# A change to a kernel

A Trainium2 kernel in raw Bass. Each change is traced through the code before it is run; then its result is given, and at the end why.

## The inputs

From the reference program:

~~~python
kernel_name = 'mk_gnn_preln_d2_gnn_r8_a7d9f8'
~~~

The reference program's inputs, by name, type and shape:

~~~text
x: float32 [12500, 32]
src: int32 [400000]
dst: int32 [400000]
edge_attr_16: float32 [400000, 16]
edge_weight: float32 [400000]
L0_gnn_W_bond: float32 [16, 1024]
L0_gnn_b_bond: float32 [1024]
L0_gnn_W_ih: float32 [96, 32]
L0_gnn_W_hh: float32 [96, 32]
L0_gnn_b_ih: float32 [96]
L0_gnn_b_hh: float32 [96]
~~~

## The kernel

This version passes the check below. Parts that the changes do not touch are left out, as marked.

~~~python
from contextlib import ExitStack
import concourse.bass as bass
from concourse import mybir
F32 = mybir.dt.float32
BF16 = mybir.dt.bfloat16
I32 = mybir.dt.int32
ALU = mybir.AluOpType
ACT = mybir.ActivationFunctionType
AX = mybir.AxisListType
P = 128
STEPS = 4
CH = 4
# ... lines 13 to 15 left out
J1 = 25
# ... lines 17 to 28 left out
    def __init__(self, engine, sem, base=0):
        self.engine, self.sem, self.base, self.n = engine, sem, base, 0
# ... lines 31 to 34 left out
def pairs(engine, total, body):
    with engine.Fori(0, total // 2) as i:
        body(i * 2, 0, i)
        body(i * 2 + 1, 1, i)
    if total % 2:
        body(total - 1, 0, total // 2)
def pairs_after_first(engine, total, body):
    body(0, 0, 0, True)
    if total > 2:
        with engine.Fori(0, (total - 1) // 2) as i:
            body(i * 2 + 1, 1, i, False)
            body(i * 2 + 2, 0, i + 1, False)
    if total % 2 == 0:
        body(total - 1, 1, total // 2 - 1, False)
def gnn_program(nc, x, src, dst, attr, weight, w_bond, b_bond, w_ih, w_hh, b_ih, b_hh, out):
    N, D = x.shape
    E = src.shape[0]
    KA = attr.shape[1]
    assert D == 32 and KA == 16 and E % (P * J1) == 0
    HB = up(N, P) // P
# ... lines 55 to 57 left out
    IT1 = T1 // J1
# ... lines 59 to 67 left out
    NT = J3 * CPT
    NGR = IT3 // GI
    GW = GI * NT
    assert T3 * P < BIG and T2 * P < BIG and HB <= P and HB * D <= 7 * 512 and NT == P and T2 % 4 == 0
    r3 = nc.dram_tensor("edges_by_node", [T3 * P, W3], F32).ap()
    m2 = nc.dram_tensor("messages_by_bucket", [T2 * P, D + 1], F32).ap()
    st = nc.dram_tensor("chunk_sums", [NCH, D], F32).ap()
    ht = nc.dram_tensor("h_table", [HG * P, D], F32).ap()
# ... lines 76 to 81 stand in the diff
            return outer.enter_context(nc.semaphore(name))
        def alloc(stack):
            def sb(name, shape, dt=F32):
                return stack.enter_context(nc.sbuf_tensor(name, shape, dt))
            def pb(name, shape, dt=F32):
                return stack.enter_context(nc.psum_tensor(name, shape, dt))
            return sb, pb
        sb, _ = alloc(outer)
        iota_b = sb("iota_b", [P, P], BF16)
        iota1_b = sb("iota1_b", [P, P], BF16)
        iota1_f = sb("iota1_f", [P, P])
        part_f = sb("part_f", [P, 1])
        ident_f = sb("ident_f", [P, P])
        ident_b = sb("ident_b", [P, P], BF16)
        after_b = sb("after_b", [P, P], BF16)
        rest_b = sb("rest_b", [P, P], BF16)
        before_f = sb("before_f", [P, P])
        before_b = sb("before_b", [P, P], BF16)
        ones_f = sb("ones_f", [P, P])
        minus2 = sb("minus2", [P, 1])
        ones_b = sb("ones_b", [P, P], BF16)
# ... lines 103 to 113 left out
        def hold(engine):
            engine.sem_inc(s_seen, 1)
# ... lines 116 to 120 left out
        with ExitStack() as sort:
            sb, pb = alloc(sort)
            lo_s = sb("lo_s", [P, IT1 + 1, J1], BF16)
            hi_s = sb("hi_s", [P, IT1 + 1, J1], BF16)
            lo_d = sb("lo_d", [P, IT1 + 1, J1], BF16)
            hi_d = sb("hi_d", [P, IT1 + 1, J1], BF16)
            groups = [(a, a + JG) for a in range(0, J1, JG)]
            def onehots(eng, out, key, width):
                n = out.shape[1]
                return eng.tensor_tensor(out, iota_b[:, 0:width].unsqueeze(1).broadcast_to([P, n, width]),
                                         key.unsqueeze(2).broadcast_to([P, n, width]), ALU.is_equal)
# ... lines 132 to 137 stand in the diff
            s_zero = sem("zeros_made")
            s_fill = sem("tables_cleared")
            s_oh_v = sem("onehots_by_vector")
            s_oh_a = sem("onehots_by_scalar")
# ... lines 142 to 144 left out
            with ExitStack() as c1:
                sb, pb = alloc(c1)
                oh_s = [sb(f"oh_s{b}", [P, J1, P], BF16) for b in range(2)]
                oh_hs = [sb(f"oh_hs{b}", [P, J1, HB], BF16) for b in range(2)]
                oh_hd = [sb(f"oh_hd{b}", [P, J1, HB], BF16) for b in range(2)]
                oh_d = [sb(f"oh_d{b}", [P, J1, P], BF16) for b in range(2)]
                dist = sb("distance", [P, J1, P], BF16)
                key_v = [sb(f"key_v{b}", [P, 3, J1], BF16) for b in range(2)]
# ... lines 153 to 158 stand in the diff
                iota_i = sb("iota_i", [P, P], I32)
                part_i = sb("part_i", [P, 1], I32)
                pnode_s = pb("pnode_s", [P, P])
                pnode_d = pb("pnode_d", [P, P])
                block = c1.enter_context(nc.Block())
                @block.sync
                def _(sp):
# ... lines 166 to 171 stand in the diff
                        flat = table.rearrange("(p a) w -> p (a w)", p=P)
                        for at in range(0, flat.shape[1], 3200):
                            m = min(3200, flat.shape[1] - at)
                            sp.dma_start(flat[:, at:at + m], zeros[:, 0:m]).then_inc(s_fill, 16)
# ... lines 176 to 181 stand in the diff
                    pool.iota(part_i[:], [[1, 1]], base=0, channel_multiplier=1).then_inc(s_iota, 1)
                    pool.memset(zeros[:], 0.0).then_inc(s_iota, 1)
                    pool.memset(one_fill[:], 1.0).then_inc(s_iota, 1)
                    pool.wait_ge(s_iota, 4)
                    pool.sem_inc(s_zero, 1)
                @block.vector
                def _(dve):
# ... lines 189 to 191 left out
                    ch(dve.tensor_copy(iota_b[:], iota_i[:]))
                    ch(dve.tensor_copy(part_f[:], part_i[:]))
                    ch(dve.tensor_scalar(iota1_f[:], iota_f[:], 1.0, None, ALU.add))
                    ch(dve.tensor_scalar(ident_f[:], iota_f[:], part_f[:, 0:1], None, ALU.is_equal))
                    ch(dve.tensor_copy(ident_b[:], ident_f[:]))
                    ch(dve.tensor_scalar(before_f[:], iota_f[:], part_f[:, 0:1], None, ALU.is_gt))
                    ch(dve.tensor_copy(before_b[:], before_f[:]))
                    ch(dve.tensor_scalar(after_b[:], iota_f[:], part_f[:, 0:1], None, ALU.is_lt))
                    ch(dve.tensor_scalar(rest_b[:], iota_f[:], part_f[:, 0:1], None, ALU.is_le))
                    ch(dve.memset(ones_f[:], 1.0))
                    ch(dve.memset(minus2[:], -2.0))
                    ch(dve.memset(zrow[:], 0.0))
                    ch(dve.memset(oh_s[1][:, 0, :], 0.0))
                    dve.sem_inc(s_const, 1)
                    for keys in (lo_s, hi_s, lo_d, hi_d):
                        ch(dve.memset(keys[:, IT1], 0.0))
                    for n, (hi, lo) in enumerate(((hi_s, lo_s), (hi_d, lo_d))):
                        dve.wait_ge(s_keys, 16 * (n + 1))
                        ch(dve.tensor_scalar(tmp_i[:], key_i[:], 7, None, ALU.logical_shift_right))
# ... lines 211 to 216 stand in the diff
                        dve.wait_ge(s_cnt, it + 1)
                        st_ = Chain(dve, s_cv, it * 3 + base)
                        for k, key in enumerate((lo_s, hi_s, hi_d)):
                            st_(dve.tensor_copy(key_v[b][:, k, :], of(key, it)))
                        onehots(dve, oh_s[b][:], key_v[b][:, 0, :], P)
                        onehots(dve, oh_hs[b][:], key_v[b][:, 1, :], HB)
                        onehots(dve, oh_hd[b][:], key_v[b][:, 2, :], HB).then_inc(s_oh_v, 1)
                    pairs(dve, IT1, build)
                    ch.n += 3 * IT1
                    dve.wait_ge(s_cnt, IT1 + 2)
# ... lines 227 to 230 left out
                def _(act):
                    act.wait_ge(s_split, 2)
                    def build(it, b, i):
                        act.wait_ge(s_cnt, it + 1)
                        act.mul(neg[b][:], of(lo_d, it), -1.0).then_inc(s_neg, 1)
                        act.wait_ge(s_neg, it + 1)
                        act.wait_ge(s_oh_a, it)
                        for u in range(J1):
                            last = act.activation(dist[:, u, :], iota_b[:], ACT.Abs, bias=neg[b][:, u:u + 1], scale=1.0)
                        last.then_inc(s_dist, 1)
                        act.wait_ge(s_dist, it + 1)
                        act.activation(oh_d[b][:], dist[:], ACT.Relu, bias=ones_f[:, 0:1], scale=-1.0).then_inc(s_oh_a, 1)
                    pairs(act, IT1, build)
                @block.tensor
                def _(pe):
# ... lines 246 to 249 left out
                    def count(it, b, i):
                        pe.wait_ge(s_oh_v, it + 1)
                        pe.wait_ge(s_oh_a, it + 1)
                        for u in range(J1):
                            pe.matmul(pnode_s[:, 0:HB], oh_s[b][:, u, :], oh_hs[b][:, u, :], start=False, stop=False, skip_group_check=True)
                            last = pe.matmul(pnode_d[:, 0:HB], oh_d[b][:, u, :], oh_hd[b][:, u, :], start=False, stop=False, skip_group_check=True)
                        last.then_inc(s_cnt, 1)
# ... lines 257 to 263 left out
            with ExitStack() as c2:
                sb, pb = alloc(c2)
# ... lines 266 to 272 left out
                first = sb("first_chunk", [P, HB])
                colsum = sb("colsum", [P, HB])
                t1 = sb("plan_tmp", [P, HB])
                ps = pb("plan_psum", [P, 512])
# ... lines 277 to 284 left out
                def _(dve):
                    ch = Chain(dve, s_cv, steps_v[0])
                    one = ones_f[:, 0:1].broadcast_to([P, HB])
                    def product(*job):
                        jobs.append(job)
                        dve.sem_inc(s_pv, 1)
# ... lines 291 to 342 left out
                def _(pe):
                    for n, job in enumerate(jobs):
                        pe.wait_ge(s_pv, n + 1)
                        if job[0] == "transpose":
                            pe.transpose(job[1], job[2], ident_f[:]).then_inc(s_pp, 1)
# ... lines 348 to 392 stand in the diff
                place = [sb(f"place{b}", [P, J1], I32) for b in range(2)]
                slot = sb("slot", [P, J1])
# ... lines 395 to 493 stand in the diff
                        act.copy(row[b][:, :, W_WEIGHT], wt[b][:])
                        act.copy(row[b][:, :, W_DST].bitcast(I32), di[b][:])
                        act.add(row[b][:, :, W_LO_D], of(lo_d, it), 1.0).then_inc(s_row, 1)
                    pairs(act, IT1, body)
# ... lines 498 to 529 stand in the diff
                        for q in (2, 3):
                            ch(dve.scalar_tensor_tensor(out=quarter[:], in0=slot[:], scalar=float(q * QS), in1=quarter[:],
                                                        op0=ALU.is_ge, op1=ALU.add))
                        ch(dve.scalar_tensor_tensor(out=si[:], in0=quarter[:], scalar=-float(QS), in1=slot[:],
                                                    op0=ALU.mult, op1=ALU.add))
# ... lines 535 to 545 left out
                    def place_m2_a(ch, b):
                        ch(dve.tensor_copy(si[:], bpos[b][:]))
# ... lines 548 to 551 left out
                        ch(dve.tensor_tensor(ti[:], ti[:], pos, ALU.bitwise_or))
                        ch(dve.tensor_scalar(si[:], si[:], 7 + L2, 7 + L2, ALU.logical_shift_right, ALU.logical_shift_left))
                        dve.tensor_tensor(pos, si[:], ti[:], ALU.bitwise_or).then_inc(s_place, 1)
# ... lines 555 to 592 stand in the diff
                    ch = Chain(dve, s_v3, last * KP + base)
                    for n in range(len(stages)):
                        place_stage(n, ch, last, last % 2, last // 2)
                @block.gpsimd
                def _(pool):
                    for h in range(HB):
                        pool.indirect_dma_start(
                            out=flags, out_offset=bass.IndirectOffsetOnAxis(ap=flag_at[:, h:h + 1], axis=0),
# ... lines 601 to 610 left out
                    pool.wait_ge(s_sc[0], 16 * J1 * ((IT1 + 1) // 2))
                    pool.wait_ge(s_sc[1], 16 * J1 * (IT1 // 2))
                    pool.wait_ge(s_flag, 16 * HB)
        lay = ExitStack()
        with lay:
# ... lines 616 to 631 left out
            def norm_relu(dve, ch, xin, xout, tmp):
# ... lines 633 to 638 left out
                dve.sem_inc(s_sq, 1)
# ... lines 640 to 646 left out
            with ExitStack() as c6:
                sb, pb = alloc(c6)
# ... lines 649 to 683 left out
                def _(dve):
                    ch = Chain(dve, s_cv, steps_v[0])
                    ch(dve.memset(xs[:, FULL:HG, :], 0.0)) if FULL < HG else None
                    dve.sem_inc(s_xz, 1)
                    ch(dve.memset(wx[:], 0.0))
                    dve.sem_inc(s_wz, 1)
# ... lines 690 to 697 left out
                    dve.sem_inc(s_xz, 1)
# ... lines 699 to 735 left out
            GPB = 2
            NB = J3 // GPB
            RING = 4
            KC = K1 * CPT
            with ExitStack() as c7:
                sb, pb = alloc(c7)
# ... lines 742 to 773 left out
                def _(sp):
                    def step(s):
                        def group(n0, ng, b, i, g, past):
                            for j in range(GI):
                                sp.wait_ge(s_a, n0 + j + 1)
                                sp.wait_ge(s_hb, n0 + j + 1)
                                sp.dma_start(rec[j][:], rows3[bass.ds(g * GI + j, 1)].rearrange("a p w -> (a p) w")).then_inc(s_rec[j], 16)
                            sp.wait_ge(s_scan, ng + 1)
                            sp.dma_start(fl[b][:], flag_rows[bass.ds(g, 1)].rearrange("a q c -> (a q) c")
                                         .unsqueeze(1).broadcast_to([NQ, QP, GW])).then_inc(s_fl[b], 16)
# ... lines 784 to 786 left out
                        for q in range(NQ - 1):
                            sp.dma_start(cr[:, q, :], st[QC * (q + 1) - 1:QC * (q + 1), :].broadcast_to([P, D])).then_inc(s_cr, 16)
# ... lines 789 to 796 left out
                def _(pool):
                    def step(s):
# ... lines 799 to 817 left out
                        for g in range(NG):
                            for h in range(g * GB, (g + 1) * GB):
                                pool.indirect_dma_start(
                                    out=sums[:, h, :], out_offset=None, in_=st,
                                    in_offset=bass.IndirectOffsetOnAxis(ap=last_chunk[:, h:h + 1], axis=0)).then_inc(s_g[g], 16)
                    nsteps(pool, step)
                @block.vector
                def _(dve):
# ... lines 826 to 833 left out
                    dve.sem_inc(s_a, GI)
                    dve.sem_inc(s_hb, GI)
                    dve.sem_inc(s_scan, 2)
                    def step(s):
                        def make_a(n, ng, j, b):
                            dve.wait_ge(s_rec[j], ng * 16 + 16)
                            dve.wait_ge(s_t, n * NB + NB)
                            dve.tensor_tensor(am[b][:], rec[j][:, :, 0:K1].unsqueeze(3).broadcast_to([P, J3, K1, CPT]),
                                              mask_ps.unsqueeze(1).unsqueeze(1).broadcast_to([P, J3, K1, CPT]),
                                              ALU.mult).then_inc(s_a, 1)
                        def scan(ng, b, uses):
# ... lines 845 to 848 left out
                            dve.tensor_tensor_scan(sc[b][:], fl[b][:], pm[:, 0:GW],
                                                   sc[1 - b][:, GW - 1:GW], ALU.mult, ALU.add).then_inc(s_scan, 1)
# ... lines 851 to 872 left out
                        def aggregate(g):
# ... lines 874 to 877 left out
                            for q in range(NQ - 1):
                                ch(dve.tensor_tensor(crt[:], cr[:, q, :].unsqueeze(1).broadcast_to([P, GB, D]),
                                                     spans[:, q, c].unsqueeze(2).broadcast_to([P, GB, D]), ALU.mult))
                                add = dve.tensor_tensor(agg, agg, crt[:], ALU.add)
                                if q < NQ - 2:
                                    ch(add)
                                else:
                                    add.then_inc(s_agg, 1)
                                    dve.wait_ge(s_agg, s * NG + g + 1)
                        def update(g):
# ... lines 888 to 891 left out
                            dve.tensor_tensor(tn[:], tn[:], pg[:, 0:GB, 2 * D:3 * D], ALU.add).then_inc(s_pre, 1)
# ... lines 893 to 895 left out
                            dve.tensor_tensor(h, tw[:], tn[:], ALU.add).then_inc(s_new, 1)
# ... lines 897 to 905 left out
                def _(pe):
                    pe.sem_inc(s_t, 2 * NB)
                    pe.sem_inc(s_msg, 2)
                    pe.sem_inc(s_tr, 2)
                    def step(s):
                        def weigh(ng, b, copied, part):
# ... lines 912 to 914 left out
                            for k in range(K1 * part // GI, K1 * (part + 1) // GI):
                                last = pe.matmul(pm[:, 0:GW], wb[:, k, :], ts[b][:, k, :], start=(k == 0), stop=(k == K1 - 1))
                            if part == GI - 1:
                                last.then_inc(s_msg, 1)
                        def turn_scan(ng, b):
# ... lines 920 to 922 left out
                            for t in range(GI):
                                last = pe.transpose(px[:, t, :], sc[b][:, t * NT:(t + 1) * NT], ident_f[:])
                            last.then_inc(s_tr, 1)
                        def group(n0, ng, b, i, g_, past):
                            for j in range(GI):
                                pe.wait_ge(s_a, n0 + (j + GI + 1))
                                pe.wait_ge(s_hb, n0 + (j + GI + 1))
                                for g in range(NB):
# ... lines 931 to 935 left out
                                    for u in range(g * GPB, (g + 1) * GPB):
                                        at = (u - g * GPB) * KC
                                        last = pe.matmul(pt[g % RING][:, at:at + KC], hq[j % 2][:, u, :, :].rearrange("p q d -> p (q d)"),
                                                         am[j % 2][:, u, :, :].rearrange("p k c -> p (k c)"), start=True, stop=True)
                                    last.then_inc(s_t, 1)
# ... lines 941 to 945 left out
                        for g in range(NG):
                            pe.wait_ge(s_agg, s * NG + g + 1)
                            pe.wait_ge(s_ct, s * NG + g)
                            for h in range(GB):
                                last = pe.transpose(pt[h // 4][0:2 * D + 2, (h % 4) * P:(h % 4 + 1) * P],
                                                    cat[:, g * GB + h, :], ident_f[:])
                            last.then_inc(s_catt, 1)
                            pe.wait_ge(s_ct, s * NG + g + 1)
                            pe.wait_ge(s_pre, s * NG + g)
                            for h in range(GB):
                                last = pe.matmul(pg[:, h, :], ct[:, h, :], wx[:], start=True, stop=True)
                            last.then_inc(s_gate, 1)
                    nsteps(pe, step)
                @block.scalar
                def _(act):
                    act.sem_inc(s_ts, RING)
                    act.sem_inc(s_sc, 1)
                    def step(s):
                        def store(ng, b, uses, g_):
                            act.wait_ge(s_tr, ng + 3)
                            act.wait_ge(s_st[b], uses * (16 * GI))
                            act.copy(sct[b][:], px[:]).then_inc(s_sc, 1)
# ... lines 968 to 971 left out
                        def spread_h(n, ng, j):
                            act.wait_ge(s_hg[j], ng * (16 * J3) + 16 * J3)
                            act.wait_ge(s_t, n * NB + NB)
                            for q in range(NQ):
                                k = slice(q * QP, (q + 1) * QP)
                                last = act.copy(hq[j % 2][k, :, q, :], hb[j][k, :, :])
                            last.then_inc(s_hb, 1)
                        def group(n0, ng, b, i, g_, past):
                            act.wait_ge(s_msg, ng + 1)
                            for j in range(GI):
                                spread_h(n0 + j, ng, j)
                                for g in range(NB):
# ... lines 984 to 987 left out
                                    at = j * NT + g * w
# ... lines 989 to 994 left out
                        for g in range(NG):
# ... lines 996 to 998 left out
                            act.copy(ct[:, 4:GB, :], pt[1][0:2 * D + 2, 0:(GB - 4) * P].rearrange("p (h l) -> p h l", l=P)).then_inc(s_ct, 1)
# ... lines 1000 to 1028 left out
            with ExitStack() as c8:
                sb, pb = alloc(c8)
# ... lines 1031 to 1059 left out
                def _(sp):
# ... lines 1061 to 1065 left out
                    def spread(g, b, i):
                        sp.wait_ge(s_gt, g + 1)
                        for j in range(GI):
                            sp.dma_start(gl[b][:, j, :].rearrange("c (q d) -> c q d", d=D),
                                         gx_rows[bass.ds(g * GI + j, 1)].rearrange("a c q d -> (a c) q d")).then_inc(s_gl[b], 16)
                        sp.wait_ge(s_gsc, g + 1)
                        sp.dma_start(fl[b][:], flag_rows[bass.ds(g, 1)].rearrange("a q c -> (a q) c")
                                     .unsqueeze(1).broadcast_to([NQ, QP, GW])).then_inc(s_fl2[b], 16)
                    def rows(g, b, i):
                        for j in range(GI):
                            sp.wait_ge(s_mm, (g * GI + j) * MP + MP)
                            sp.dma_start(rec[j][:], rows3[bass.ds(g * GI + j, 1)].rearrange("a p w -> (a p) w")).then_inc(s_rl[j], 16)
                            if j == 0:
                                sp.wait_ge(s_gst[b], i * (16 * GI) + 16 * GI)
                            sp.dma_start(ge[j][:].rearrange("p u d -> p (u d)"),
                                         gs_chunks[bass.ds(g * GI + j, 1)].rearrange("a k w -> (a k) w")
                                         .unsqueeze(1).broadcast_to([NQ * CPT, CH, J3 * D])).then_inc(s_ge[j], 16)
                    message_groups(sp, spread, rows)
                @block.vector
                def _(dve):
# ... lines 1086 to 1088 left out
                    dve.sem_inc(s_xz2, 1)
# ... lines 1090 to 1096 left out
                    dve.sem_inc(s_sq, 1)
# ... lines 1098 to 1103 left out
                    dve.sem_inc(s_g7, 1)
# ... lines 1105 to 1108 left out
                    dve.sem_inc(s_sv, 1)
# ... lines 1110 to 1156 left out
                def _(pe):
# ... lines 1158 to 1161 left out
                    def spread(g, b, i):
# ... lines 1163 to 1165 left out
                        for j in range(GI):
                            last = pe.transpose(pgt[:, j * NT:(j + 1) * NT], gl[b][:, j, :], ident_f[:])
# ... lines 1168 to 1171 left out
                        for j in range(GI):
                            last = pe.transpose(pgb[:, j, :], gpm[:, j, :], ident_f[:])
# ... lines 1174 to 1202 left out
            with ExitStack() as c9:
                sb, pb = alloc(c9)
# ... lines 1205 to 1227 left out
                def _(dve):
                    dve.memset(zero[:], 0.0).then_inc(s_z8, 1)
                    def build(it, b, i):
                        dve.wait_ge(s_ldn[b], i * 16 + 16)
                        dve.wait_ge(s_sum, it + 1)
                        for u in range(J2):
                            last = dve.tensor_scalar(on[b][:, u, :], iota1_f[:], mr[b][:, u, D:D + 1], None, ALU.is_equal)
                        last.then_inc(s_on, 1)
# ... lines 1236 to 1242 left out
                def _(pe):
# ... lines 1244 to 1247 left out
                    def body(it, b, i):
                        regs = [hi_registers(pe, pack_d, it * G + g) for g in range(G)]
                        pe.wait_ge(s_on, it + 1)
                        for u in range(J2):
                            last = pe.matmul(acc[:, bass.ds(regs[u // 4][u % 4] * D, D)], on[b][:, u, :], mr[b][:, u, 0:D],
                                             start=False, stop=False, skip_group_check=True)
                        last.then_inc(s_sum, 1)
# ... lines 1255 to 1273 left out
~~~

## The check

Each version is built for the chip and then run in the instruction-level simulator with its race detector on. The run must end, and the outputs must be finite and agree with the reference within bounds. A version can fail by a data race, a semaphore race, a deadlock, NaN or inf, wrong values, a read of memory that it has not written, or a refusal by the build. The simulator fills memory that was never written with NaN and refuses most reads of bytes that still belong to an earlier tile.

## Change 1, to the kernel above

~~~diff
--- before.py
+++ after.py
@@ -76,6 +76,8 @@
     gx = nc.dram_tensor("g_by_chunk", [NCH, D], F32).ap()
     gs = nc.dram_tensor("g_of_every_chunk", [NCH, D], F32).ap()
     flags = nc.dram_tensor("carry_flags", [NCH, 1], F32).ap()
+    keys_d = nc.dram_tensor("source_keys", [E], F32).ap()
+    lo_d_s = nc.dram_tensor("source_low_keys", [E], BF16).ap()
     outer = ExitStack()
     with outer:
         def sem(name):
@@ -132,6 +134,7 @@
             def of(keys, it):
                 return keys[:, bass.ds(it, 1), :].rearrange("p a u -> p (a u)")
             s_keys = sem("keys_loaded")
+            s_tab = sem("key_tables_stored")
             s_iota = sem("iotas_made")
             s_const = sem("constants_made")
             s_split = sem("keys_split")
@@ -153,6 +156,7 @@
                 neg = [sb(f"neg_lo_d{b}", [P, J1]) for b in range(2)]
                 key_i = sb("key_i", [P, IT1, J1], I32)
                 tmp_i = sb("tmp_i", [P, IT1, J1], I32)
+                key_fl = sb("key_as_float", [P, IT1, J1])
                 zeros = sb("zeros", [P, 3200])
                 one_fill = sb("one_fill", [P, NCH // P])
                 iota_f = sb("iota_f", [P, P])
@@ -166,6 +170,8 @@
                     sp.dma_start(key_i[:], src.rearrange("(i p u) -> p i u", p=P, u=J1)).then_inc(s_keys, 16)
                     sp.wait_ge(s_split, 1)
                     sp.dma_start(key_i[:], dst.rearrange("(i p u) -> p i u", p=P, u=J1)).then_inc(s_keys, 16)
+                    sp.dma_start(keys_d.rearrange("(i p u) -> p i u", p=P, u=J1), key_fl[:]).then_inc(s_tab, 16)
+                    sp.dma_start(lo_d_s.rearrange("(i p u) -> p i u", p=P, u=J1), lo_s[:, 0:IT1]).then_inc(s_tab, 16)
                     sp.wait_ge(s_zero, 1)
                     n = 0
                     for table in (r3, m2, gx):
@@ -176,6 +182,7 @@
                             n += 1
                     sp.dma_start(flags.rearrange("(p a) w -> p (a w)", p=P), one_fill[:]).then_inc(s_fill, 16)
                     sp.wait_ge(s_fill, 16 * (n + 1))
+                    sp.wait_ge(s_tab, 32)
                 @block.gpsimd
                 def _(pool):
                     pool.iota(iota_i[:], [[1, P]], base=0, channel_multiplier=0).then_inc(s_iota, 1)
@@ -211,6 +218,8 @@
                         ch(dve.tensor_copy(hi[:, 0:IT1], tmp_i[:]))
                         ch(dve.tensor_scalar(tmp_i[:], key_i[:], 127, None, ALU.bitwise_and))
                         ch(dve.tensor_copy(lo[:, 0:IT1], tmp_i[:]))
+                        if n == 0:
+                            ch(dve.tensor_copy(key_fl[:], key_i[:]))
                         dve.sem_inc(s_split, 1)
                     base = steps_v[0] + ch.n
                     def build(it, b, i):
@@ -348,45 +357,53 @@
                         else:
                             pe.matmul(job[0], job[1], job[2], start=True, stop=True).then_inc(s_pp, 1)
             s_ld = [sem(f"edges_loaded{b}") for b in range(2)]
+            s_kr = [sem(f"key_rows_loaded{b}") for b in range(2)]
+            s_lo = [sem(f"low_key_rows_loaded{b}") for b in range(2)]
             s_row = sem("rows_made")
             s_sc = [sem(f"rows_scattered{b}") for b in range(2)]
             s_v3 = sem("place_chain")
             s_flag = sem("flags_scattered")
             s_init = sem("starts_in_psum")
-            s_ob = sem("onehots_built")
+            s_cst = sem("constants_in_psum")
+            s_kv = sem("keys_copied")
+            s_oh = sem("src_onehots_built")
             s_obd = sem("dst_onehots_built")
-            s_nd = sem("dst_keys_negated")
-            s_dd = sem("dst_distances_made")
-            s_kv = sem("keys_copied")
-            s_tp = sem("onehots_transposed")
-            s_ev = sem("transposes_copied")
-            s_same = sem("src_row_in_psum")
+            s_abs = sem("distances_from_low_keys")
+            s_ot = sem("transposed_onehots_built")
+            s_bx = sem("earlier_of_bucket")
+            s_bxr = sem("earlier_of_bucket_read")
+            s_bp = sem("bucket_places_summed")
             s_nf = sem("next_free_copied")
+            s_add = sem("tiles_added")
             s_look = sem("slots_looked_up")
-            s_add = sem("tile_added")
-            s_bx = sem("earlier_of_bucket")
-            s_bxr = sem("bucket_place_read")
-            s_lr = sem("slot_read")
+            s_lr = sem("slots_read")
+            s_lk = sem("slots_summed")
             s_rp = sem("repetitions_counted")
             s_place = sem("places_made")
             with ExitStack() as c3:
                 sb, pb = alloc(c3)
+                S = 5
+                NS = J1 // S
+                BATCHES = ((0, 2), (2, S))
+                NB3 = len(BATCHES)
                 at_ = [sb(f"attr{b}", [P, J1, KA]) for b in range(2)]
                 wt = [sb(f"weight{b}", [P, J1]) for b in range(2)]
                 di = [sb(f"dst{b}", [P, J1], I32) for b in range(2)]
                 row = [sb(f"row{b}", [P, J1, W3]) for b in range(2)]
-                key_v = [sb(f"key3_{b}", [P, 2, J1], BF16) for b in range(2)]
-                key_f = [sb(f"key3_f{b}", [P, 3, J1]) for b in range(2)]
-                key_t = [sb(f"key_t{b}", [2 * J1, P], BF16) for b in range(2)]
-                row_of = sb("row_of", [2 * J1, J1, P], BF16)
-                negd = [sb(f"neg_hi_d{b}", [P, J1]) for b in range(2)]
-                distd = [sb(f"distance3_{b}", [P, HB], BF16) for b in range(2)]
+                key_v = [sb(f"key3_{b}", [P, 3, J1], BF16) for b in range(2)]
+                key_f = [sb(f"key3_f{b}", [P, J1]) for b in range(2)]
+                key_row = [sb(f"key_row{b}", [P, P * J1]) for b in range(2)]
+                lo_row = [sb(f"low_key_row{b}", [P, P * J1], BF16) for b in range(2)]
+                dist3 = [sb(f"distance3_{b}", [P, S, P], BF16) for b in range(2)]
+                ot_f = [sb(f"ot_f{b}", [P, J1, P]) for b in range(2)]
                 o_lo = [sb(f"o_lo{b}", [P, J1, P], BF16) for b in range(2)]
                 o_hi = [sb(f"o_hi{b}", [P, J1, HB], BF16) for b in range(2)]
-                o_bd = [sb(f"o_bd{b}", [P, J1, HB], BF16) for b in range(2)]
-                ot_f = [sb(f"ot_f{b}", [P, P]) for b in range(2)]
-                nfs = [sb(f"next_free{b}", [P, HB]) for b in range(2)]
-                junk = sb("junk", [P, HB])
+                o_bd = sb("o_bd", [P, 2 * J1 + S, HB], BF16)
+                neg_part = sb("neg_part", [P, 1])
+                nfs = [sb(f"next_free{k}", [P, HB]) for k in range(NB3)]
+                junk = sb("junk", [P, 3, P], BF16)
+                prod_b = sb("earlier_times_bucket", [P, S, HB])
+                prod_l = sb("slots_times_bucket", [P, S, HB])
                 rep_ = [sb(f"repetitions{b}", [P, J1]) for b in range(2)]
                 look = [sb(f"looked_up{b}", [P, J1]) for b in range(2)]
                 bpos = [sb(f"bucket_place{b}", [P, J1]) for b in range(2)]
@@ -395,99 +412,107 @@
                 quarter = sb("quarter", [P, J1])
                 si = sb("slot_i", [P, J1], I32)
                 ti = sb("slot_t", [P, J1], I32)
-                ptp = [pb(f"ptp{b}", [P, 8, P], BF16) for b in range(2)]
-                psame = [pb(f"psame{b}", [P, 512]) for b in range(2)]
-                plook = [pb(f"plook{b}", [P, 512]) for b in range(2)]
+                plook = [pb(f"plook{k}", [P, 512]) for k in range(2)]
+                pcon = pb("constants_psum", [P, 4, P])
                 nextf = pb("nextf", [P, 512])
                 nextb = pb("nextb", [P, 512])
                 block = c3.enter_context(nc.Block())
                 LS = QP.bit_length() - 1
                 L3 = J3.bit_length() - 1
                 L2 = J2.bit_length() - 1
-                def ring(b, u):
-                    return (b * J1 + u) % 2
+                EI = P * J1
+                SW = S * HB
+                def bank(ps):
+                    return ps[:, 0:SW].rearrange("p (j h) -> p j h", h=HB)
+                def dst_tiles(first, n):
+                    return o_bd[:, first:first + n, :].rearrange("p j h -> p (j h)")
                 @block.sync
                 def _(sp):
+                    def low_keys(it, b):
+                        sp.wait_ge(s_ot, it * NS + NS)
+                        hold(sp)
+                        sp.dma_start(lo_row[b][:], lo_d_s[bass.ds(it * EI, EI)].unsqueeze(0).broadcast_to([P, EI])).then_inc(s_lo[b], 16)
                     def load(it, b, i):
+                        low_keys(it, b)
+                        e = bass.ds(it * EI, EI)
+                        sp.wait_ge(s_rp, it * NS + NS)
+                        hold(sp)
+                        sp.dma_start(key_row[b][:], keys_d[e].unsqueeze(0).broadcast_to([P, EI])).then_inc(s_kr[b], 16)
                         sp.wait_ge(s_row, it + 1)
-                        e = bass.ds(it * (P * J1), P * J1)
+                        hold(sp)
                         sp.dma_start(at_[b][:], attr[e, :].rearrange("(p u) k -> p u k", p=P)).then_inc(s_ld[b], 16)
                         sp.dma_start(wt[b][:], weight[e].rearrange("(p u) -> p u", p=P)).then_inc(s_ld[b], 16)
                         sp.dma_start(di[b][:], dst[e].rearrange("(p u) -> p u", p=P)).then_inc(s_ld[b], 16)
                     pairs(sp, IT1, load)
+                    sp.wait_ge(s_ot, IT1 * NS + NS)
+                    sp.dma_start(lo_row[IT1 % 2][:], lo_d_s[0:EI].unsqueeze(0).broadcast_to([P, EI])).then_inc(s_lo[IT1 % 2], 16)
+                    sp.wait_ge(s_lo[IT1 % 2], 16 * (IT1 // 2 + 1))
                 @block.tensor
                 def _(pe):
                     pe.matmul(nextf[:, 0:HB], ident_f[:], slots[:], start=True, stop=False, skip_group_check=True)
-                    pe.matmul(nextb[:, 0:HB], ident_f[:], starts[:], start=True, stop=False, skip_group_check=True).then_inc(s_init, 1)
-                    def body(it, b, i):
-                        def turn(u):
-                            k = ring(b, u)
-                            if u <= 1:
-                                pe.wait_ge(s_ob, it * J1 + u + 1)
-                            if u == 0:
+                    for j in range(S):
+                        last = pe.matmul(nextb[:, j * HB:(j + 1) * HB], ident_f[:], starts[:], start=True, stop=False, skip_group_check=True)
+                    last.then_inc(s_init, 1)
+                    def body(it, b, i, first):
+                        for s in range(NS):
+                            t = it * NS + s
+                            at = b * J1 + s * S
+                            if s == 0:
+                                pe.wait_ge(s_obd, it + 1)
+                            if first and s == 0:
+                                for r in range(1, S):
+                                    pe.matmul(nextb[:, r * HB:SW], ones_b[:], dst_tiles(0, S - r), start=False, stop=False, skip_group_check=True)
+                            else:
+                                pe.wait_ge(s_bxr, t)
+                                was = at - S if s or b else 2 * J1 - S
                                 hold(pe)
-                                pe.transpose(ptp[k][0:2 * J1, 1, :], key_v[b][:].rearrange("p a u -> p (a u)"), ident_b[:])
-                            pe.transpose(ptp[k][:, 0, :], o_lo[b][:, u, :], ident_b[:]).then_inc(s_tp, 1)
-                        def rest(u):
-                            pe.wait_ge(s_bxr, it * J1 + u + 1)
-                            pe.matmul(nextb[:, 0:HB], rest_b[:], o_bd[b][:, u, :], start=False, stop=False, skip_group_check=True)
-                        turn(0)
-                        for u in range(J1):
-                            t, k = it * J1 + u, ring(b, u)
-                            if u:
-                                rest(u - 1)
-                            if u == 0:
-                                pe.wait_ge(s_obd, t + 1)
-                            pe.matmul(nextb[:, 0:HB], before_b[:], o_bd[b][:, u, :], start=False, stop=False,
+                                pe.matmul(nextb[:, 0:SW], rest_b[:], dst_tiles(was, S), start=False, stop=False, skip_group_check=True)
+                                for r in range(1, S):
+                                    pe.matmul(nextb[:, 0:SW], ones_b[:], dst_tiles(was + r, S), start=False, stop=False, skip_group_check=True)
+                            pe.matmul(nextb[:, 0:SW], before_b[:], dst_tiles(at, S), start=False, stop=False,
                                       skip_group_check=True).then_inc(s_bx, 1)
-                            if u + 1 < J1:
-                                turn(u + 1)
-                            pe.wait_ge(s_ev, t + 3)
-                            pe.matmul(psame[k][:, 0:P], row_of[:, u, :], key_t[b][:], start=True, stop=True).then_inc(s_same, 1)
-                            pe.wait_ge(s_nf, t + 1)
-                            pe.matmul(nextf[:, 0:HB], o_lo[b][:, u, :], o_hi[b][:, u, :], start=False, stop=False,
-                                      skip_group_check=True).then_inc(s_add, 1)
-                            pe.matmul(plook[k][:, 0:HB], ot_f[k][:], nfs[k][:], start=True, stop=True).then_inc(s_look, 1)
-                        rest(J1 - 1)
-                    pe.sem_inc(s_look, 2)
-                    pairs(pe, IT1, body)
+                            if s == 0:
+                                pe.wait_ge(s_oh, it * 2 + 2)
+                            pe.wait_ge(s_ot, t + 1 + 2 * NS)
+                            for k, (j0, j1) in enumerate(BATCHES):
+                                pe.wait_ge(s_nf, t * NB3 + k + 1)
+                                hold(pe)
+                                for j in range(j0, j1):
+                                    last = pe.matmul(nextf[:, 0:HB], o_lo[b][:, s * S + j, :], o_hi[b][:, s * S + j, :], start=False, stop=False,
+                                                     skip_group_check=True)
+                                last.then_inc(s_add, 1)
+                                if k == 0:
+                                    pe.wait_ge(s_lr, t + 1)
+                                    hold(pe)
+                                for j in range(j0, j1):
+                                    last = pe.matmul(plook[(b + s) % 2][:, j * HB:(j + 1) * HB], ot_f[b][:, s * S + j, :], nfs[k][:],
+                                                     start=True, stop=True, skip_group_check=True)
+                            last.then_inc(s_look, 1)
+                    pairs_after_first(pe, IT1, body)
                 @block.scalar
                 def _(act):
                     act.sem_inc(s_row, 2)
-                    act.sem_inc(s_ev, 2)
+                    act.sem_inc(s_ot, 2 * NS)
+                    act.mul(neg_part[:], part_f[:], -1.0).then_inc(s_abs, 1)
                     act.wait_ge(s_init, 1)
-                    def negate(it, b):
-                        act.mul(negd[b][:], of(hi_d, it), -1.0).then_inc(s_nd, 1)
-                    def build_bd(it, b, u):
-                        t, k = it * J1 + u, ring(b, u)
-                        if u == 0:
-                            act.wait_ge(s_nd, it + 1)
-                        act.activation(distd[k][:], iota_b[:, 0:HB], ACT.Abs, bias=negd[b][:, u:u + 1], scale=1.0).then_inc(s_dd, 1)
-                        act.wait_ge(s_dd, t + 1)
-                        act.activation(o_bd[b][:, u, :], distd[k][:], ACT.Relu, bias=ones_f[:, 0:1], scale=-1.0).then_inc(s_obd, 1)
-                    negate(0, 0)
-                    build_bd(0, 0, 0)
-                    build_bd(0, 0, 1)
+                    def transposed(it, b, i, s):
+                        t = it * NS + s
+                        if s == 0:
+                            act.wait_ge(s_lo[b], i * 16 + 16)
+                        by_tile = lo_row[b][:].rearrange("l (p u) -> l u p", u=J1)
+                        act.wait_ge(s_abs, t + 1)
+                        act.activation(dist3[s % 2][:], by_tile[:, s * S:(s + 1) * S, :], ACT.Abs, bias=neg_part[:, 0:1], scale=1.0).then_inc(s_abs, 1)
+                        act.wait_ge(s_abs, t + 2)
+                        act.activation(ot_f[b][:, s * S:(s + 1) * S, :], dist3[s % 2][:], ACT.Relu, bias=ones_f[:, 0:1], scale=-1.0).then_inc(s_ot, 1)
+                    for s in range(NS):
+                        transposed(0, 0, 0, s)
                     def body(it, b, i):
-                        def copy(u):
-                            t, k = it * J1 + u, ring(b, u)
-                            act.wait_ge(s_tp, t + 1)
-                            if u == 0:
-                                act.copy(key_t[b][:], ptp[k][0:2 * J1, 1, :])
-                            act.copy(ot_f[k][:], ptp[k][:, 0, :]).then_inc(s_ev, 1)
-                        copy(0)
-                        for u in range(J1):
-                            t, k = it * J1 + u, ring(b, u)
-                            act.wait_ge(s_add, t)
-                            act.copy(nfs[k][:], nextf[:, 0:HB]).then_inc(s_nf, 1)
-                            if u + 1 < J1:
-                                copy(u + 1)
-                            if u == J1 - 3:
-                                negate(it + 1, 1 - b)
-                            if u + 2 < J1:
-                                build_bd(it, b, u + 2)
-                            else:
-                                build_bd(it + 1, 1 - b, u + 2 - J1)
+                        for s in range(NS):
+                            for k in range(NB3):
+                                c = (it * NS + s) * NB3 + k
+                                act.wait_ge(s_add, c)
+                                act.copy(nfs[k][:], nextf[:, 0:HB]).then_inc(s_nf, 1)
+                            transposed(it + 1, 1 - b, i + b, s)
                         act.wait_ge(s_ld[b], i * 48 + 48)
                         act.wait_ge(s_sc[b], i * (16 * J1))
                         act.copy(row[b][:, :, 0:KA], at_[b][:])
@@ -498,32 +523,35 @@
                 @block.vector
                 def _(dve):
                     KP = 18
-                    AHEAD = 3
                     c0 = Chain(dve, s_v3)
                     c0(dve.memset(row[0][:, :, W_ONE], 1.0))
                     c0(dve.memset(row[1][:, :, W_ONE], 1.0))
-                    for u in range(J1):
-                        c0(dve.tensor_scalar(row_of[:, u, :], part_f[0:2 * J1, 0:1].broadcast_to([2 * J1, P]), float(u), float(P),
-                                             ALU.is_equal, ALU.mult))
-                        c0(dve.scalar_tensor_tensor(out=row_of[:, u, :], in0=part_f[0:2 * J1, 0:1].broadcast_to([2 * J1, P]),
-                                                    scalar=float(u + J1), in1=row_of[:, u, :], op0=ALU.is_equal, op1=ALU.add))
+                    c0(dve.tensor_scalar(pcon[:, 0, :], iota1_f[:], -1.0, None, ALU.add))
+                    c0(dve.memset(pcon[:, 1:3, :], 1.0))
+                    c0(dve.tensor_copy(pcon[:, 3, :], after_b[:]))
                     base = c0.n
                     dve.sem_inc(s_lr, 2)
-                    dve.sem_inc(s_rp, 2)
+                    dve.sem_inc(s_rp, 2 * NS)
                     dve.sem_inc(s_place, 2)
                     dve.wait_ge(s_init, 1)
                     def take_keys(it, b):
-                        for n, key in enumerate((hi_s, lo_s)):
+                        for n, key in enumerate((lo_s, hi_s, hi_d)):
                             dve.tensor_copy(key_v[b][:, n, :], of(key, it)).then_inc(s_kv, 1)
-                        for n, key in enumerate((lo_s, hi_s)):
-                            dve.tensor_copy(key_f[b][:, n, :], of(key, it)).then_inc(s_kv, 1)
-                        dve.wait_ge(s_kv, it * 5 + 4)
-                        dve.scalar_tensor_tensor(out=key_f[b][:, 2, :], in0=key_f[b][:, 1, :], scalar=float(P), in1=key_f[b][:, 0, :],
+                        dve.wait_ge(s_kv, it * 4 + 3)
+                        dve.scalar_tensor_tensor(out=key_f[b][:], in0=key_v[b][:, 1, :], scalar=float(P), in1=key_v[b][:, 0, :],
                                                  op0=ALU.mult, op1=ALU.add).then_inc(s_kv, 1)
-                        dve.wait_ge(s_kv, it * 5 + 5)
-                    def build(it, b, u):
-                        dve.tensor_scalar(o_lo[b][:, u, :], iota_b[:], key_f[b][:, 0, u:u + 1], None, ALU.is_equal)
-                        dve.tensor_scalar(o_hi[b][:, u, 0:HB], iota_b[:, 0:HB], key_f[b][:, 1, u:u + 1], None, ALU.is_equal).then_inc(s_ob, 1)
+                    def equal(out, n, width, key):
+                        return dve.tensor_tensor(out, pcon[:, 0, 0:width].unsqueeze(1).broadcast_to([P, n, width]),
+                                                 key.unsqueeze(2).broadcast_to([P, n, width]), ALU.is_equal)
+                    def build_dst(it, b):
+                        if b == 0:
+                            equal(o_bd[:, 2 * J1:, :], S, HB, key_v[b][:, 2, 0:S])
+                        equal(o_bd[:, b * J1:(b + 1) * J1, :], J1, HB, key_v[b][:, 2, :]).then_inc(s_obd, 1)
+                    def build_lo(it, b):
+                        equal(o_lo[b][:], J1, P, key_v[b][:, 0, :]).then_inc(s_oh, 1)
+                    def build_hi(it, b):
+                        equal(o_hi[b][:], J1, HB, key_v[b][:, 1, :]).then_inc(s_oh, 1)
+                    builds = (take_keys, build_dst, build_lo, build_hi)
                     def place_r3_a(ch, b):
                         ch(dve.tensor_tensor(slot[:], look[b][:], rep_[b][:], ALU.add))
                         ch(dve.tensor_scalar(quarter[:], slot[:], float(QS), None, ALU.is_ge))
@@ -555,38 +583,50 @@
                     stages = (place_r3_a, place_r3_b, place_r3_c, place_m2_a, place_m2_b)
                     def place_stage(n, ch, it, b, i):
                         if n == 0:
-                            dve.wait_ge(s_lr, it * J1 + J1 + 2)
-                            dve.wait_ge(s_bxr, it * J1 + J1)
-                            dve.wait_ge(s_rp, it * J1 + J1 + 2)
+                            dve.wait_ge(s_lk, it * NS + NS)
+                            dve.wait_ge(s_bp, it * NS + NS)
+                            dve.wait_ge(s_rp, it * NS + 3 * NS)
                             dve.wait_ge(s_sc[b], i * (16 * J1))
                             dve.wait_ge(s_place, it + 2)
                         stages[n](ch, b)
                     take_keys(0, 0)
-                    for u in range(AHEAD):
-                        build(0, 0, u)
+                    dve.wait_ge(s_kv, 4)
+                    for n in (1, 2, 3):
+                        builds[n](0, 0)
                     def body(it, b, i, first):
                         ch = Chain(dve, s_v3, (it - 1) * KP + base) if not first else None
-                        for u in range(J1):
-                            t, k = it * J1 + u, ring(b, u)
+                        by_tile = key_row[b][:].rearrange("l (p u) -> l u p", u=J1)
+                        for s in range(NS):
+                            t = it * NS + s
+                            tiles = slice(s * S, (s + 1) * S)
                             dve.wait_ge(s_bx, t + 1)
-                            dve.tensor_tensor_reduce(out=junk[:], in0=nextb[:, 0:HB], in1=o_bd[b][:, u, :], scale=1.0, scalar=0.0,
-                                                     op0=ALU.mult, op1=ALU.add, accum_out=bpos[b][:, u:u + 1]).then_inc(s_bxr, 1)
-                            dve.wait_ge(s_same, t + 1)
-                            dve.scalar_tensor_tensor(out=psame[k][:, 0:P], in0=psame[k][:, 0:P], scalar=key_f[b][:, 2, u:u + 1],
-                                                     in1=after_b[:], op0=ALU.is_equal, op1=ALU.mult,
-                                                     accum_out=rep_[b][:, u:u + 1]).then_inc(s_rp, 1)
-                            if u == J1 - AHEAD - 1:
-                                take_keys(it + 1, 1 - b)
-                            if u + AHEAD < J1:
-                                build(it, b, u + AHEAD)
-                            else:
-                                build(it + 1, 1 - b, u + AHEAD - J1)
-                            dve.wait_ge(s_look, t + 3)
-                            dve.tensor_tensor_reduce(out=plook[k][:, 0:HB], in0=plook[k][:, 0:HB], in1=o_hi[b][:, u, :],
-                                                     scale=1.0, scalar=0.0, op0=ALU.mult, op1=ALU.add,
-                                                     accum_out=look[b][:, u:u + 1]).then_inc(s_lr, 1)
-                            if not first and u % 4 == 2 and u // 4 < len(stages):
-                                place_stage(u // 4, ch, it - 1, 1 - b, i + b - 1)
+                            if s == 0:
+                                dve.wait_ge(s_obd, it + 1)
+                            dve.tensor_tensor(prod_b[:], bank(nextb), o_bd[:, b * J1 + s * S:b * J1 + s * S + S, :], ALU.mult).then_inc(s_bxr, 1)
+                            if s == 0:
+                                dve.wait_ge(s_kr[b], i * 16 + 16)
+                                dve.wait_ge(s_kv, it * 4 + 4)
+                            for j0, j1 in BATCHES:
+                                for j in range(j0, j1):
+                                    u, m = s * S + j, j - j0 + 1
+                                    last = dve.scalar_tensor_tensor(out=junk[:, 0:m, :], in0=by_tile[:, u - m + 1:u + 1, :], scalar=key_f[b][:, u:u + 1],
+                                                                    in1=pcon[:, 4 - m:4, :], op0=ALU.is_equal, op1=ALU.mult,
+                                                                    accum_out=rep_[b][:, u:u + 1])
+                            last.then_inc(s_rp, 1)
+                            dve.wait_ge(s_bxr, t + 1)
+                            dve.tensor_reduce(bpos[b][:, tiles], prod_b[:], AX.X, ALU.add).then_inc(s_bp, 1)
+                            if s == 1:
+                                dve.wait_ge(s_kv, it * 4 + 8)
+                            if s < len(builds):
+                                builds[s](it + 1, 1 - b)
+                            dve.wait_ge(s_look, t + 1)
+                            if s == 0:
+                                dve.wait_ge(s_oh, it * 2 + 2)
+                            dve.tensor_tensor(prod_l[:], bank(plook[(b + s) % 2]), o_hi[b][:, tiles, :], ALU.mult).then_inc(s_lr, 1)
+                            if not first:
+                                place_stage(s, ch, it - 1, 1 - b, i + b - 1)
+                            dve.wait_ge(s_lr, t + 3)
+                            dve.tensor_reduce(look[b][:, tiles], prod_l[:], AX.X, ALU.add).then_inc(s_lk, 1)
                         assert first or ch.n == KP, ch.n
                     pairs_after_first(dve, IT1, body)
                     last = IT1 - 1
~~~

### Trace

1. Hunks in order.
 - DRAM tables `keys_d` (F32) and `lo_d_s` (BF16), semaphore `s_tab`.
 - c1: SBUF `key_fl`, written by vector for n == 0; sp stores `key_fl` and `lo_s`, and waits `s_tab` 32.
 - c3 semaphores: `s_kr`, `s_lo`, `s_cst`, `s_oh`, `s_abs`, `s_ot`, `s_bp`, `s_lk` come in; `s_ob`, `s_nd`, `s_dd`, `s_tp`, `s_ev` and `s_same` go.
 - c3 buffers: `key_row`, `lo_row`, `dist3`, `ot_f` over J1 tiles, `o_bd` of 55 tiles, `nfs`, `prod_b`, `prod_l`; PSUM `plook` x2, `pcon`, `nextf`, `nextb`.
 - sync: broadcast loads of key rows.
 - tensor: `nextb` holds S = 5 column blocks; tiles go in groups of 5, batches (0,2) and (2,5).
 - scalar: `transposed` builds `ot_f` from `lo_row`.
 - vector: grouped builds, products, repetition counts, place stages.

2. Key tables in c1. Does the store read finished bytes? `ch(dve.tensor_copy(key_fl[:], key_i[:]))` and the `lo_s` copy precede `dve.sem_inc(s_split, 1)`, and sp passes `sp.wait_ge(s_split, 1)` before both stores. The reload of `key_i` also follows that wait, so the float copy has read the source keys. `s_tab` reaches 32 only when both stores have landed, so the wait closes this.

3. Space. PSUM: `plook` 2 banks, `pcon` 4*128*4 = 2048 B = 1 bank, `nextf` 1, `nextb` 1: 5 of 8. SBUF: `key_row` 2*12800, `lo_row` 2*6400, `ot_f` 2*12800, `o_lo` 2*6400 make 76800 B; with HB at most about 100, `o_hi` and `o_bd` add about 21000 B. The remaining tables depend on lines left out. No overflow shows.

4. Operand legality on vector. `equal` takes `pcon` (PSUM) and `key_v` (SBUF); the repetition op takes `key_row` (SBUF) and `pcon`; both products take one PSUM bank and one SBUF tile. The Trainium skill's PSUM page allows one PSUM tensor input, and 4-byte PSUM writes; `pcon` is fp32. With m from 1 to 3, `pcon[:, 4 - m:4, :]` starts at 3, 2 or 1, all written by the chained `c0` lines. Legal.

5. Low key rows. Semaphore `s_ot` starts at 2*NS = 10. Load 0 waits 5, load 1 waits 10; load 2 waits 15, which the five builds of tiles 0 give before `lo_row[0]` is overwritten. `transposed(it+1, 1-b, i+b, s)` waits `s_lo` at (i+b)*16+16: for it=0, slot 1, 16; for it=1, slot 0, 32. The trailing DMA supplies iteration IT1 and waits for its own count. Can sp stall scalar? Before load 3 sp needs `s_row` 3 (scalar body 0) and `s_rp` 15 (vector body 0); scalar body 2 needs load 3, later than both. No cycle.

6. `key_row` reuse: load 2 waits `s_rp` 15, which is 10 plus five groups of iteration 0, the readers of slot 0. `key_f`: vector waits `s_kv` it*4+4; `take_keys` makes 4 increments. Closed by those counts.

7. Tensor against scalar on `nextf`. Scalar copy c waits `s_add` c; tensor batch c waits `s_nf` c+1 before adding. Copy c+2 overwrites `nfs[k]` after `s_add` c+2, whose matmul is queued after the lookup of batch c; the TensorE page has matmuls completing in order. For `plook`, group t waits `s_lr` t+1 with 2 preset, so group t-2 has been read. Holds for t=0, 5 and the last.

8. `o_bd` reuse. `build_dst(it+1)` runs at s=1, after `s_bx` it*5+2. The last tensor read of the other half is at s=0 (`was` = 20 for b=1, up to tile 28; `was` = 45 for b=0, up to tile 53 of 55). Copies at 50..54 serve the wrap. Waiting on `s_bx` orders the overwrite.

9. `nextb` seeding. Does each of the five blocks keep `starts`? The lines are `for j in range(S):` and `pe.matmul(nextb[:, j * HB:(j + 1) * HB], ident_f[:], starts[:], start=True, stop=False, ...)`. All five blocks lie in one 2 KiB bank, with the same partitions. By the Trainium skill's PSUM page a first-flag matmul clears the written-bits of the whole bank over its quadrants, keeping data, then sets those of its own columns.
 - j=0: block 0 set. j=1: whole bank cleared, block 1 set, block 0 holds `starts` with clear bits. After j=4: only block 4 is set; blocks 0 to 3 are clear.

10. First group, it=0, s=0. r=1 writes `nextb[:, HB:SW]` with start=False: blocks 1, 2, 3 have clear bits, so they are overwritten by the ones product, and `starts` there is lost; block 4 adds. r=2 to 4 then add. The `before_b` matmul writes all of 0:SW: block 0 is clear and overwritten, the others add. So blocks 0 to 3 hold counts with no bucket start; block 4 holds start plus counts. Later groups use start=False only and preserve the loss. No line restores the start, and `skip_group_check=True` silences a complaint rather than the bits. The former kernel had one start matmul per bank, so nothing was lost there.

11. Consequence. `prod_b` times one-hot reduces into `bpos` for u = 5s..5s+3 without the bucket's start, 20 of every 25 tiles. `place_m2_a` turns `bpos` into message places, so edges of different buckets get the same small places and overwrite each other, while their own places stay zero. Places are still finite and within the table; the message table was cleared with zeros, so no NaN arises. The per-node sums then lack or swap messages. By contrast `plook` also has many start=True blocks in a bank, but each is a single product with no accumulation, so its data survive.

12. Weighing. Steps 2 to 8 show ordering closed by counts. Step 9 is certain on every schedule, since tensor matmuls run in order, and step 10 carries it into every group. Neither a stall nor a race comes before it. The forecast is a run that ends with finite but wrong outputs, from the four bucket-place blocks whose seed is overwritten.

Verdict before the run: it gives wrong values (chance of passing: 5 in 100).

### Result

The version read memory that it had not written, or went out of bounds.

~~~text
RuntimeError: Attempt to read data for sbuf tensor ones_b (id: 18) accessed memory that's uninitialized
~~~

## Trying a fix

The message names `ones_b`, an outer SBUF tensor. The new first group of the tensor queue reads it: `if first and s == 0` issues `pe.matmul(nextb[:, r * HB:SW], ones_b[:], ...)`. The constants block fills `before_b`, `after_b`, `rest_b` and `ones_f`, but no printed line fills `ones_b`; any writer is likely a later, left-out line. For its `nextb` products the removed loop used only `before_b` and `rest_b`. A repair must write ones before c3; beside `ones_f` it serves every reader, later groups included. Steps 9 and 10 name a second slip in the same bank: five `start=True` seeds clear each other's written-bits. Only j=0 should clear; the later blocks then find clear bits, overwrite with `starts` and keep their bits set.

~~~diff
--- before.py
+++ after.py
@@ -207,4 +207,5 @@
                     ch(dve.tensor_scalar(rest_b[:], iota_f[:], part_f[:, 0:1], None, ALU.is_le))
                     ch(dve.memset(ones_f[:], 1.0))
+                    ch(dve.memset(ones_b[:], 1.0))
                     ch(dve.memset(minus2[:], -2.0))
                     ch(dve.memset(zrow[:], 0.0))
@@ -452,5 +453,5 @@
                     pe.matmul(nextf[:, 0:HB], ident_f[:], slots[:], start=True, stop=False, skip_group_check=True)
                     for j in range(S):
-                        last = pe.matmul(nextb[:, j * HB:(j + 1) * HB], ident_f[:], starts[:], start=True, stop=False, skip_group_check=True)
+                        last = pe.matmul(nextb[:, j * HB:(j + 1) * HB], ident_f[:], starts[:], start=(j == 0), stop=False, skip_group_check=True)
                     last.then_inc(s_init, 1)
                     def body(it, b, i, first):
~~~

The memset completes in the constants chain before c3 starts, and `base = steps_v[0] + ch.n` takes its extra count along. One clearing seed leaves all five blocks holding `starts` with set bits, so every later product adds. No buffer or bank is added. The remaining risks are a left-out fixed chain count and an ordering fault in the later groups, which the stopped run never reached; the counts recounted there close, so a pass is likelier than not. Chance of passing: 76 in 100.

The patched version failed with a data race.

~~~text
RaceCondition: Single-core race (core 0)
WRITE(junk) without proper synchronization with prior op WRITE(junk) which is DVE instruction #843, but this WRITE is only synchronized with DVE instructions through #839.
Prior Instruction I-1668 : DVE TensorScalarPtr wait:S[keys_copied]>=4 out=[dt.bfloat16@junk_set:[[384, 128], [1, 128]], dt.float32@repetitions0_set:[[25, 128], [1, 1]]] in=[dt.float32@key_row0_set:[[3200, 128], [25, 128]], dt.float32@key3_f0_set:[[25, 128], [1, 1]], dt.float32@constants_psum_set+384:[[512, 128], [1, 128]]] op0=AluOpType.is_equal reverse0=False op1=AluOpType.mult reverse1=False apply_transpose=False is_tensor_scalar_addr=False is_scalar_tensor_tensor=True is_tensor_tensor_scan=False negate_second_output=False 
[cut]
~~~

### A second try, on top of the first

The first fault is gone: the run no longer reports `ones_b` as unwritten, and a fault that it hid now shows. I-1668, DVE instruction #843, is the repetition op for u=0: it writes 128 columns of `junk`, m=1. The quoted WRITE is synchronized only through #839; the text is cut before it names its own instruction, which is likely the u=1 op. The change issues five such ops per group, all into `junk[:, 0:m, :]`, with one `s_rp` increment after the last and no wait between them. Between groups the wait `s_lr` t+3 covers a later DVE instruction. Inside a group the outputs must be disjoint: m is 1, 2, 1, 2, 3, so nine tiles. Separate columns leave every semaphore count alone, unlike a wait per op.

~~~diff
--- before.py
+++ after.py
@@ -403,5 +403,5 @@
                 neg_part = sb("neg_part", [P, 1])
                 nfs = [sb(f"next_free{k}", [P, HB]) for k in range(NB3)]
-                junk = sb("junk", [P, 3, P], BF16)
+                junk = sb("junk", [P, 9, P], BF16)
                 prod_b = sb("earlier_times_bucket", [P, S, HB])
                 prod_l = sb("slots_times_bucket", [P, S, HB])
@@ -611,5 +611,6 @@
                                 for j in range(j0, j1):
                                     u, m = s * S + j, j - j0 + 1
-                                    last = dve.scalar_tensor_tensor(out=junk[:, 0:m, :], in0=by_tile[:, u - m + 1:u + 1, :], scalar=key_f[b][:, u:u + 1],
+                                    at = j0 * (j0 + 1) // 2 + m * (m - 1) // 2
+                                    last = dve.scalar_tensor_tensor(out=junk[:, at:at + m, :], in0=by_tile[:, u - m + 1:u + 1, :], scalar=key_f[b][:, u:u + 1],
                                                                     in1=pcon[:, 4 - m:4, :], op0=ALU.is_equal, op1=ALU.mult,
                                                                     accum_out=rep_[b][:, u:u + 1])
~~~

The starts become 0, 1, 3, 4 and 6 with lengths 1, 2, 1, 2 and 3: disjoint and ending at 9. The next group writes them only after `s_lr` t+3, which follows all five ops. `prod_b` and `prod_l` are already ordered by their waits. The buffer grows by 1536 bytes per partition, which the recounted tables leave room for. What remains is an ordering slip in groups the run has not reached, or wrong values at the end. Chance of passing: 77 in 100.

The patched version passed the check.

The pass confirms both cures: `ones_b` is filled before its first read, and the `junk` outputs no longer overlap. No printed line reads `junk`, so the second patch changes no result; it costs 1536 bytes per partition. The seed hunk was never tested alone, and the patched version was not run on a chip. The musts in the tries are too strict: any write of `ones_b` that is ordered before its first read would do, also inside c3, and outputs inside a group may share bytes if a wait orders each write after the one before. The first try guessed at a left-out writer of `ones_b`, and its forecast that the counts close missed the repetition ops, which have no wait between them.

## Why change 1 failed

The rule that a read of never-written memory fails comes from the stated check. Before the change the printed tensor queue read `before_b` and `rest_b`, which the constants block fills. On a chip the matmul would have multiplied by whatever bytes SBUF held, so nothing would have made the bucket places right; not run.

The second fault falls under the race detector: two vector writes to the same bytes need an order that it can see, even on one engine, and queue order alone did not count. Before the change `junk` was the output of the bucket product: each write raised `s_bxr`, the tensor queue waited for that count in `rest` before the next tile's `before_b` matmul, and the next write waited for that matmul's `s_bx`.

For the seed the rule is the one in step 9, from the Trainium skill's PSUM page. No run stopped on it: the first ended before any output, and both patched versions already had `start=(j == 0)`.

The trace in hindsight. Step 10 went wrong. It called the r = 1 matmul "the ones product" and assumed that `ones_b` held ones; asking who writes this newly read tile would have shown the gap. Step 12 then put wrong values first, though the uninitialized read comes in the same opening group.

Steps 9 and 10 follow the PSUM page on the lost seed, but no run tested it alone. Step 11's "20 of every 25 tiles" agrees with four of five blocks. Its account of the final damage was not run, and its claim that the places stay finite rests on the same assumption about `ones_b`.

Step 12 says that steps 2 to 8 close the ordering, but they do not cover all of vector's. Step 4 checked the operands of the repetition op and not its scratch output, so no step asked what lies between two writes of `junk`. The second run failed there. `prod_b` and `prod_l` were not visited either; their waits do order the reuse, and the patched version passed with them unchanged.

To carry over. When a change starts reading a constant tile that was already allocated, find the line that fills that exact name before tracing any arithmetic that uses it; `ones_f` being filled says nothing about `ones_b`. When it issues several instructions with no wait between them, check whether their outputs share bytes, scratch outputs included, even one that nothing reads.
